# A change to a kernel

A Trainium2 kernel in raw Bass. Each change is traced through the code before it is run; then its result is given, and at the end why.

## The inputs

From the reference program:

~~~python
kernel_name = 'mk_gnn_resnorm_d2_gnn_r32_2594b8'
~~~

The reference program's inputs, by name, type and shape:

~~~text
x: float32 [3125, 16]
src: int32 [103125]
dst: int32 [103125]
edge_attr_13: float32 [103125, 13]
L0_gnn_W1: float32 [16, 16]
L0_gnn_b1: float32 [16]
L0_gnn_W2: float32 [16, 16]
L0_gnn_b2: float32 [16]
L1_gnn_fnet_w1: float32 [13, 32]
L1_gnn_fnet_b1: float32 [32]
L1_gnn_fnet_w2: float32 [32, 256]
L1_gnn_fnet_b2: float32 [256]
L1_gnn_gru_w_ih: float32 [48, 16]
L1_gnn_gru_w_hh: float32 [48, 16]
L1_gnn_gru_b_ih: float32 [48]
L1_gnn_gru_b_hh: float32 [48]
~~~

## The kernel

This version passes the check below. Parts that the changes do not touch are left out, as marked.

~~~python
import concourse.bass as bass
from concourse import mybir
from contextlib import ExitStack
# ... lines 4 to 19 stand in the diff
PAIRS = (PE_MAX + 1) // 2
KEYS, LOWS = 2, 13
EC = PE_MAX * P
WIN = 7
SLOTS = CH * WIN
SPAN = 64
BLK = 458
BLOCKS = 7
# ... lines 28 to 37 stand in the diff
def gnn_kernel(nc, x_in, xg_in, src_in, src_flat, dst_in, first_in, edge_t, w1_in, b1_in, gw1_in, gb1_in, gw2_in, gb2_in,
               w2_in, b2_in, wih_t, whh_in, bih_in, bhh_in, ident_in, iota_in, wide_in, twice_h, twice_l, slot_in, keys_in, out):
    f32, i32, bf16, f16 = mybir.dt.float32, mybir.dt.int32, mybir.dt.bfloat16, mybir.dt.float16
    ALU, ACT, AX = mybir.AluOpType, mybir.ActivationFunctionType, mybir.AxisListType
    ds = bass.ds
    ctx = ExitStack()
    with ctx:
        def sb(name, shape, dt=f32):
            return ctx.enter_context(nc.sbuf_tensor(name, shape, dt))
# ... lines 47 to 49 left out
        adj = arena[:, :].bitcast(bf16).rearrange("p (l n) -> p l n", n=AC)
        taken = [0]
        def carve(floats, parts=P):
            at = taken[0]
# ... lines 54 to 71 left out
        idx = [carve(POOL_MAX).bitcast(i32) for s in range(4)]
        wide = carve(ACCW)
        block_iota = carve(BLK)
        w2row = carve(FEAT * FEAT, HIDDEN)
        b2row = carve(FEAT * FEAT, 1)
        g_hidden = carve(HIDDEN)
        g_hidden_t = carve(P, HIDDEN)
        g_prod = carve(FEAT * FEAT).rearrange("p (i o) -> p i o", o=FEAT)
        g_msg = carve(FEAT)
# ... lines 81 to 119 stand in the diff
        gw2_blocks = sb("gw2_blocks", [P, GROUP * FEAT])
        gb = [sb("gb1", [P, FEAT]), sb("gb2", [P, FEAT])]
        wih = sb("wih", [FEAT, GATES])
        bih = sb("bih", [P, GATES])
        bhh = sb("bhh", [P, GATES])
        w2q = sb("w2q", [128, 4, FEAT])
        b2m = sb("b2m", [FEAT, FEAT])
        iota = sb("iota", [P, SPAN])
        iota_h = sb("iota_h", [P, 2 * P], bf16)
        iota_l = sb("iota_l", [P, 2 * LS * WIN], bf16)
        keys = sb("keys", [P, KEYS])
# ... lines 131 to 138 stand in the diff
        inv_deg = sb("inv_deg", [P, NT, 1])
        stat = sb("stat", [P, NT, 1])
        var = sb("var", [P, NT, 1])
        count = sb("count", [P, NT, 1])
        worst = sb("worst", [P, 8])
        flag_f = sb("flag_f", [1, 1])
# ... lines 145 to 159 stand in the diff
        w1_in_place = sem("w1_in_place")
        ones_set = sem("ones_set")
        edges_in = [sem(f"edges_in{s}") for s in range(2)]
# ... lines 163 to 171 left out
        adj_summed = sem("adj_summed")
        adj_kept = sem("adj_kept")
        tail_zero = sem("tail_zero")
        counted = sem("counted")
        mlp_done = sem("mlp_done")
        hidden_ready = sem("hidden_ready")
        hidden_stored = [sem(f"hidden_stored{s}") for s in range(2)]
# ... lines 179 to 197 left out
        gathered = [[sem(f"gathered{g}_{s}") for s in range(4)] for g in range(2)]
# ... lines 199 to 236 left out
        sqrt_in = sem("sqrt_in")
        sqrt_out = sem("sqrt_out")
# ... lines 239 to 244 stand in the diff
        GCN_BANKS = [(0, 0, 10), (1, 10, 20), (2, 20, NT)]
        GATE_BANKS = [(4, 0, 10), (5, 10, 20), (6, 20, NT)]
        def steps(eng, step):
            for c in range(6):
                step(c, c % 2, c % 4, c // 4 + 1)
            with nc.Fori(0, CHUNKS // 4 - 2, engines=[eng.engine], hint_back_edge=True) as i:
                for k in range(6, 10):
                    step(i * 4 + k, k % 2, k % 4, i + (k // 4 + 1))
            for c in range(CHUNKS - 4, CHUNKS):
                step(c, c % 2, c % 4, c // 4 + 1)
# ... lines 255 to 264 stand in the diff
        def pair_count(s, j):
            own = (CH - POOL_T[s] + 1) // 2
            return 1 if j // 2 < own - 1 else 1 + PAIRS - own
        def later(c, n):
            return not isinstance(c, int) or c >= n
        def within(c, ahead):
            return not isinstance(c, int) or c + ahead < CHUNKS
        block = ctx.enter_context(nc.Block())
        @block.sync
        def _(sp):
            sp.dma_start(dst_i, dst_in).then_inc(ints_in, 16)
            sp.dma_start(gidx[:, :], src_in).then_inc(ints_in, 16)
# ... lines 277 to 284 left out
            loads += [(gb[0][:, :], gb1_in.to_broadcast([P, FEAT])), (gb[1][:, :], gb2_in.to_broadcast([P, FEAT])),
                      (bih[:, :], bih_in.to_broadcast([P, GATES])), (bhh[:, :], bhh_in.to_broadcast([P, GATES]))]
            assert len(loads) == N_CONSTS + 1
            for to, what in loads:
                sp.dma_start(to, what).then_inc(consts_in, 16)
            sp.wait_ge(w1_zero, 1)
            for j in range(MLP_T):
                cols = slice(j * HIDDEN, (j + 1) * HIDDEN)
                sp.dma_start(w1_blocks[1 + j * EDGE_FEAT:1 + (j + 1) * EDGE_FEAT, cols], w1_in).then_inc(w1_in_place, 16)
                sp.dma_start(w1_blocks[0:1, cols], b1_in).then_inc(w1_in_place, 16)
            sp.wait_ge(ones_set, 1)
# ... lines 296 to 302 stand in the diff
                    sp.sem_inc(load_turn, 1)
                sp.dma_start(edges_sb[s][1:MLP_ROWS, :], edge_t[:, ds(c * (2 * P), 2 * P)]).then_inc(edges_in[s], 16)
                if later(c, 1):
                    store_hidden(c - 1, 1 - s)
# ... lines 307 to 313 stand in the diff
                    sp.sem_inc(load_turn, 1)
                w = (CH - POOL_T[r % 2]) * P
                sp.dma_start(key_row[r][:, 0:w], keys_flat[:, ds(c * (CH * P) + POOL_T[r % 2] * P, w)].to_broadcast([P, w])
                             ).then_inc(key_row_in[r], 16)
            def load_hidden(g, c, r):
                if later(c, 4):
                    sp.wait_ge(summed, c + (g * CHUNKS - 3))
                    sp.sem_inc(load_turn, 1)
                sp.dma_start(hidden_ring[r], hidden_dram[:, ds(c * CW, CW)]).then_inc(hidden_in[r], 16)
            for k in range(GCN1, GRU2 + 1):
# ... lines 324 to 326 left out
                if k == GCN1:
                    sp.dma_start(x0.rearrange("p t f -> p (t f)"), x_in).then_inc(x0_in, 16)
                    with sp.If(general < 1):
                        sp.dma_start(key_f.bitcast(i32), src_flat).then_inc(flat_in, 16)
                        sp.wait_ge(keys_made, 1)
                        sp.dma_start(key_p.bitcast(i32), src_in).then_inc(sources_in, 16)
                        sp.dma_start(keys_dram, key_f16).then_inc(keys_stored, 16)
                        sp.wait_ge(keys_stored, 16)
                    sp.nop()
# ... lines 336 to 343 stand in the diff
                                load_keys(g, c, c)
                                load_hidden(g, c, c)
                        def step(c, s, r, n):
                            if within(c, 2):
                                load_keys(g, c + 2, (r + 2) % 4)
                                load_hidden(g, c + 2, (r + 2) % 4)
                        steps(sp, step)
# ... lines 351 to 356 left out
                    with sp.Else():
                        with sp.Fori(0, TILES) as t:
                            sp.wait_ge(g_transposed, t + (1 + g * TILES))
                            sp.sem_inc(load_turn, 1)
                            sp.dma_start(g_hidden, hidden_dram[:, ds(t * HIDDEN, HIDDEN)]).then_inc(g_hidden_in[g], 16)
# ... lines 362 to 367 left out
        def _(pool):
            pool.wait_ge(flag_ready, 1)
            general = pool.value_load(flag_i[0:1, 0:1], min_val=0, max_val=1)
            for ph in range(GCN1, GRU2 + 1):
# ... lines 372 to 386 left out
                with pool.Else():
                    with pool.Fori(0, TILES) as t:
# ... lines 389 to 394 left out
                pool.nop()
        @block.scalar
# ... lines 397 to 414 stand in the diff
                nc.scalar.activation(turned[0:FEAT, 3 * P:4 * P], bank[0][0:FEAT, 3 * P:4 * P], ACT.Copy).then_inc(turned_kept, 1)
            def copy_window(g, c, s):
                if later(c, 2):
# ... lines 418 to 420 left out
                nc.scalar.activation(window[s], window_all[:, ds(c * SLOTS, SLOTS)], ACT.Copy).then_inc(window_copied, 1)
            def copy_sums(g, c, s):
                act.wait_ge(summed, c + (1 + g * CHUNKS))
                if later(c, 2):
                    act.wait_ge(slotted, c + (g * CHUNKS - 1))
                nc.scalar.activation(sums_sb[s], sum_bank[s][:, 0:TW], ACT.Copy)
                nc.scalar.activation(xsum_sb[s], sum_bank[s][0:FEAT, TW:TW + SLOTS], ACT.Copy).then_inc(sums_copied, 1)
            def copy_slots(g, c, s):
# ... lines 429 to 431 left out
                nc.scalar.activation(slots_sb[s], slot_bank[0:SLOTS, 0:FEAT], ACT.Copy).then_inc(slots_copied, 1)
            for ph in range(DEG, GRU2 + 1):
                g = ph - GRU1
                if ph >= GRU1:
                    keep_turned(2 + g)
                    act.wait_ge(gates_done, g + 1)
                    for k, (t0, t1) in enumerate(GROUPS):
                        b, c0 = (k + 1, 0) if k < 3 else (3, GROUP * GATES)
                        last = nc.scalar.activation(gate_h[:, t0:t1, :], bank[b][:, c0:c0 + (t1 - t0) * GATES]
                                                    .rearrange("p (t g) -> p t g", g=GATES), ACT.Copy)
# ... lines 442 to 452 stand in the diff
                            copy_sums(g, c, s)
                            if later(c, 1):
                                copy_slots(g, c - 1, 1 - s)
# ... lines 456 to 463 stand in the diff
                            nc.scalar.activation(g_hidden_t, bank[7][0:HIDDEN, 256:256 + P], ACT.Copy).then_inc(g_hidden_ready, 1)
                act.nop()
# ... lines 466 to 476 left out
        def _(dve):
            chained = [0, 0, 0]
            def link(ins):
                chained[0] += 1
                ins.then_inc(v_step, 1)
                dve.wait_ge(v_step, chained[0])
# ... lines 483 to 501 left out
            nc.vector.tensor_copy(first_f[0:CH, :], first_i[:, :])
            nc.vector.tensor_copy(dst_f, dst_i).then_inc(dst_ready, 1)
            link(nc.vector.tensor_copy(src_f, gidx[:, :]))
            def over_128(to, what, link):
                link(nc.vector.tensor_scalar(to, what, -63.5, 1.0 / P, ALU.add, ALU.mult))
                link(nc.vector.tensor_scalar(to, to, 12582912.0, None, ALU.add))
                link(nc.vector.tensor_scalar(to, to, -12582912.0, None, ALU.add))
            over_128(l_f, src_f, link)
            link(nc.vector.scalar_tensor_tensor(src_f, l_f, -float(P), src_f, ALU.mult, ALU.add))
# ... lines 511 to 523 stand in the diff
            nc.vector.tensor_reduce(worst[:, 0:1], rel_f, AX.X, ALU.max)
            link(nc.vector.tensor_reduce(worst[:, 1:2], rel_f, AX.X, ALU.min))
# ... lines 526 to 540 stand in the diff
            nc.vector.memset(carry_key[:, 0:1], 128.0)
            nc.vector.scalar_tensor_tensor(carry_key[:, 1:SUBS].rearrange("p (k o) -> p k o", o=1), behind, 32.0,
                                           l_f.rearrange("p (k j) -> p k j", j=SUB)[:, 0:SUBS - 1, SUB - 1:SUB], ALU.mult, ALU.add)
            nc.vector.tensor_reduce(worst[:, 6:7], src_f[:, 0:SUBS - 1], AX.X, ALU.min)
            link(nc.vector.tensor_copy(worst[:, 7:8], base_f[:, 0:1]))
            for k, bound, how in ((0, WIN, ALU.is_ge), (1, 0, ALU.is_lt), (2, W - WIN + 1, ALU.is_ge), (3, SPAN - WIN + 1, ALU.is_ge),
                                  (4, WIN + 1, ALU.is_ge), (5, 1, ALU.is_lt), (6, 0, ALU.is_lt), (7, 1, ALU.is_ge)):
                last = nc.vector.tensor_scalar(worst[:, k:k + 1], worst[:, k:k + 1], float(bound), None, how)
            link(last)
            nc.vector.tensor_reduce(stat[:, 0, :], worst[:, :], AX.X, ALU.max).then_inc(flags_sum, 1)
            dve.wait_ge(flags_sum, 2)
            link(nc.vector.tensor_scalar(flag_f[:, :], bank[7][0:1, 256:257], 0.5, None, ALU.is_ge))
            link(nc.vector.tensor_copy(flag_i[:, :], flag_f[:, :]))
            dve.nop().then_inc(flag_ready, 1)
            general = dve.value_load(flag_i[0:1, 0:1], min_val=0, max_val=1)
            dve.wait_ge(consts_in, 16 * (N_CONSTS + 1))
            dve.wait_ge(xw_done, 1)
            nc.vector.tensor_copy(slot_node[:, :], xw_bank[0:SLOTS, NT * FEAT:NT * FEAT + CHUNKS])
            nc.vector.tensor_copy(y[:, :, :], xw_bank[:, 0:NT * FEAT].rearrange("p (t f) -> p t f", f=FEAT))
# ... lines 560 to 582 stand in the diff
                    dve.wait_ge(added, c + g * CHUNKS)
                nodes = acc[:, ds(first, SPAN)]
                nc.vector.tensor_tensor(nodes, nodes, place_bank[0:FEAT, 0:SPAN], ALU.add).then_inc(added, 1)
            def take_idx(g, c, r, n):
                if later(c, 4):
                    dve.wait_ge(gathered[g][r], (n - 1) * (16 * POOL_T[r % 2]))
                nc.vector.tensor_copy(idx[r][:, 0:POOL_T[r % 2]], gidx[:, ds(c * CH, POOL_T[r % 2])]).then_inc(idx_ready, 1)
            def make_key_hot(g, c, s, r, n):
                dve.wait_ge(key_row_in[r], (n + g * SLOT_USES[r]) * 16)
                if later(c, 2):
# ... lines 593 to 597 left out
            def make_low(c, s):
                mine = CH - POOL_T[s]
                of = low_f[:, ds(c * CH + POOL_T[s], mine)].rearrange("p (j o) -> p j o", o=1)
                nc.vector.tensor_tensor(low_hot[:, ds(c * PE_MAX, mine), 0:LOWS], of.to_broadcast([P, mine, LOWS]),
                                        iota[:, 0:LOWS].rearrange("p (o b) -> p o b", o=1).to_broadcast([P, mine, LOWS]),
                                        ALU.is_equal).then_inc(low_ready, 1)
            def make_window(c):
                of = rel[:, ds(c * CH, CH)].rearrange("p (j o) -> p j o", o=1)
                nc.vector.tensor_tensor(window_all[:, ds(c * SLOTS, SLOTS)].rearrange("p (j n) -> p j n", n=WIN), of.to_broadcast([P, CH, WIN]),
                                        iota[:, 0:WIN].rearrange("p (o n) -> p o n", o=1).to_broadcast([P, CH, WIN]),
                                        ALU.is_equal).then_inc(window_ready, 1)
            def pick_low(g, c, s, r):
# ... lines 610 to 615 left out
                mine = CH - POOL_T[s]
# ... lines 617 to 625 left out
                nc.vector.tensor_reduce(xsrc[r][:, POOL_T[s]:CH, :], picked[:, 0:mine, :, :], AX.X, ALU.add).then_inc(xsrc_ready, 1)
            def split(of, to, left, made, link):
# ... lines 628 to 631 left out
                nc.vector.tensor_copy(to(2), left).then_inc(made, 1)
            def make_place(g, c, s):
                if later(c, 2):
                    dve.wait_ge(placed, c + (g * CHUNKS - 1))
                nc.vector.tensor_scalar(place[s], iota[0:SLOTS, 0:SPAN], slot_node[:, ds(c, 1)], None,
                                        ALU.is_equal).then_inc(place_ready, 1)
# ... lines 638 to 661 left out
            def general_tiles(ph):
                g = ph - GRU1
                with dve.Fori(0, TILES) as t:
                    dve.wait_ge(g_blocks, t + (1 + ph * TILES))
                    if ph > DEG:
                        nc.vector.tensor_copy(g_idx, gidx[:, ds(t, 1)]).then_inc(g_idx_ready, 1)
# ... lines 668 to 673 left out
                    if ph >= GRU1:
# ... lines 675 to 679 left out
                        nc.vector.tensor_reduce(g_msg, g_prod.rearrange("p i o -> p o i"), AX.X, ALU.add).then_inc(g_msg_ready, 1)
# ... lines 681 to 687 left out
            for ph in range(DEG, GRU2 + 1):
                g = ph - GRU1
                if ph >= GRU1:
                    by_feature = table_all.rearrange("p (a b) f -> p a f b", a=KEYS)
                    split(by_feature, lambda k: parts[:, k, :, :, :], picked[:, 0:KEYS, :, :], parts_ready, link)
                    link(nc.vector.memset(acc, 0.0))
                    dve.wait_ge(gates_kept, g + 1)
                    link(nc.vector.tensor_tensor(gate_h, gate_h, over_nodes(bhh[:, :], NT), ALU.add))
# ... lines 696 to 704 stand in the diff
                        split(table, lambda k: gcn_parts[:, :, k, :], z, gcn_parts_ready, link_fast)
                        if ph == GCN1:
                            dve.wait_ge(flat_in, 16)
                            link_fast(nc.vector.tensor_copy(key_f, key_f.bitcast(i32)))
                            over_128(key_p, key_f, link_fast)
                            link_fast(nc.vector.scalar_tensor_tensor(key_f, key_p, -float(P), key_f, ALU.mult, ALU.add))
                            link_fast(nc.vector.tensor_scalar(key_p, key_p, float(LOWS), float(P), ALU.is_ge, ALU.mult))
                            nc.vector.tensor_tensor(key_f16, key_f, key_p, ALU.add).then_inc(keys_made, 1)
                            dve.wait_ge(sources_in, 16)
                            link_fast(nc.vector.tensor_copy(key_p, key_p.bitcast(i32)))
# ... lines 715 to 722 left out
                    else:
                        def step(c, s, r, n):
                            if within(c, 2):
                                make_key_hot(g, c + 2, s, (r + 2) % 4, n + (r + 2) // 4)
                            if later(c, 3):
                                add_placed(g, c - 3, 1 - s, window_first(c - 3))
                            if within(c, 3):
                                take_idx(g, c + 3, (r + 3) % 4, n + (r + 3) // 4)
                            widen(g, c, s, r, n)
                            if later(c, 1):
                                make_place(g, c - 1, 1 - s)
                            if within(c, 1):
                                if g == 0:
                                    make_low(c + 1, 1 - s)
                                    make_window(c + 1)
                                pick_low(g, c + 1, 1 - s, (r + 1) % 4)
# ... lines 739 to 748 left out
                        for c, first in [(c, window_first(c)) for c in range(CHUNKS - 3, CHUNKS)]:
                            add_placed(g, c, c % 2, first)
                        dve.wait_ge(added, (g + 1) * CHUNKS)
                        dve.nop().then_inc(node_free, 1)
                        if g == 0:
                            for c in range(3):
                                dve.wait_ge(gathered[0][c], SLOT_USES[c] * 16 * POOL_T[c % 2])
                                take_idx(1, c, c, 1)
                            make_key_hot(1, 0, 0, 0, 1)
# ... lines 758 to 764 stand in the diff
                    dve.nop().then_inc(node_free if ph >= GRU1 else g_node_free, 1)
                    if ph == DEG:
                        dve.wait_ge(counted, 1)
                        link_general(nc.vector.tensor_copy(count[:, :, :], count_bank[:, 0:NT * FEAT].rearrange("p (t f) -> p t f", f=FEAT)[:, :, 0:1]))
                    elif ph <= GCN2:
                        dve.wait_ge(counted, ph + 1)
                        link_general(nc.vector.tensor_copy(y[:, :, :], bank[7][:, 0:NT * FEAT].rearrange("p (t f) -> p t f", f=FEAT)))
                link(dve.nop())
                if ph == DEG:
# ... lines 774 to 824 left out
                        nc.vector.tensor_copy(y[:, :, :], z).then_inc(out_ready, 1)
        @block.tensor
# ... lines 827 to 833 stand in the diff
            pe.wait_ge(consts_in, 16 * (N_CONSTS + 1))
            mm(xw_bank[0:SLOTS, NT * FEAT:NT * FEAT + CHUNKS], slot_matrix, first_f[:, :], start=True, stop=True)
            def by_groups(to, weights, width):
                for k, (t0, t1) in enumerate(GROUPS):
                    n = (t1 - t0) * FEAT
                    last = mm(to(k, (t1 - t0) * width), turned[0:n, k * P:(k + 1) * P], weights[0:n, 0:(t1 - t0) * width],
                              start=True, stop=True)
                return last
            def turn_groups(of):
# ... lines 843 to 847 left out
            by_groups(lambda k, w: xw_bank[:, k * GW:k * GW + w], gw1_blocks, FEAT).then_inc(xw_done, 1)
            pe.wait_ge(flags_sum, 1)
            mm(bank[7][0:1, 256:257], stat[:, 0, :], ones[:, 0:1], start=True, stop=True).then_inc(flags_sum, 1)
            pe.wait_ge(flag_ready, 1)
            general = pe.value_load(flag_i[0:1, 0:1], min_val=0, max_val=1)
            pe.wait_ge(ones_set, 1)
            pe.wait_ge(w1_in_place, 16 * 2 * MLP_T)
            def edge_mlp(c, s, h):
                last = mm(mlp_bank[s][:, h * MLP_T * HIDDEN:(h + 1) * MLP_T * HIDDEN], edges_sb[s][:, h * P:(h + 1) * P],
                          w1_blocks[:, :], start=True, stop=True)
                if h == 1:
                    last.then_inc(mlp_done, 1)
            def edges_alone(c, s, m):
                pe.wait_ge(edges_in[s], m * 16)
                if later(c, 2):
                    pe.wait_ge(hidden_ready, c - 1)
# ... lines 864 to 896 stand in the diff
                    for t in range(t0, t1):
                        at = (t - t0) * 3 * FEAT
                        for l in range(NT):
                            last = mm(bank[b][:, at:at + 3 * FEAT], adj[:, l, t * P:(t + 1) * P], gcn_parts[:, l, :, :],
                                      start=(l == 0), stop=(l == NT - 1))
                    last.then_inc(gcn_done, 1)
            def pick(g, c, s):
                pe.wait_ge(key_hot_ready, c + (1 + g * CHUNKS))
                for j in range(CH - POOL_T[s]):
                    if j % 2 == 0 and later(c, 1):
                        pe.wait_ge(picked_low, pairs_until(g, c) + (j // 2 + 1 - PAIRS))
                    to = pick_bank[j // 2][:, (j % 2) * LOWS * FEAT:(j % 2 + 1) * LOWS * FEAT]
# ... lines 909 to 931 left out
            def slot_sums(g, c, s):
# ... lines 933 to 935 left out
                to = slot_bank[0:SLOTS, 0:FEAT]
# ... lines 937 to 939 left out
                mm(to, xsum_sb[s], b2m[:, :], start=False, stop=True).then_inc(slotted, 1)
            def place_slots(g, c, s):
# ... lines 942 to 945 left out
                mm(place_bank[0:FEAT, 0:SPAN], slots_sb[s], place[s], start=True, stop=True).then_inc(placed, 1)
            def general_tiles(ph):
                g = ph - GRU1
                with pe.Fori(0, TILES) as t:
                    if ph >= GRU1:
                        pe.wait_ge(g_prod_ready, t + (1 + g * TILES))
                        pe.wait_ge(g_hidden_in[g], t * 16 + 16)
                        mm(bank[7][0:HIDDEN, 256:256 + P], g_hidden, ident[:, :], start=True, stop=True).then_inc(g_transposed, 1)
                        pe.wait_ge(g_hidden_ready, t + (1 + g * TILES))
                        weights = bank[7][:, 0:FEAT * FEAT]
                        mm(weights, g_hidden_t, w2row, start=True, stop=False).then_inc(g_weights_begun, 1)
                        pe.wait_ge(g_weights_begun, t + (1 + g * TILES))
                        mm(weights, ones[0:1, :], b2row, start=False, stop=True).then_inc(g_weights, 1)
# ... lines 959 to 967 left out
            for ph in range(DEG, GRU2 + 1):
# ... lines 969 to 977 left out
                with pe.If(general < 1):
                    if ph == DEG:
                        steps_of_two(pe, adjacency)
                        pe.wait_ge(tail_zero, 1)
# ... lines 982 to 986 left out
                    else:
                        def step(c, s, r, n):
                            if within(c, 1):
                                pick(g, c + 1, 1 - s)
                            window_sums(g, c, s, r, n)
                            if later(c, 1):
                                slot_sums(g, c - 1, 1 - s)
                            if later(c, 2):
                                place_slots(g, c - 2, s)
# ... lines 996 to 998 left out
                        steps(pe, step)
                        place_slots(g, CHUNKS - 2, 0)
                        slot_sums(g, CHUNKS - 1, 1)
                        place_slots(g, CHUNKS - 1, 1)
# ... lines 1003 to 1009 stand in the diff
                    if ph < GRU1:
                        pe.wait_ge(g_node_free, ph + 1)
                        for t in range(NT):
                            last = mm(bank[7][:, t * FEAT:(t + 1) * FEAT], acc[:, t * P:(t + 1) * P], ident[0:FEAT, 0:FEAT],
# ... lines 1014 to 1016 left out
                if ph == GCN1:
# ... lines 1018 to 1020 left out
                    by_groups(lambda k, w: bank[1][:, k * GW:k * GW + w], gw2_blocks, FEAT).then_inc(weighed, 1)
# ... lines 1022 to 1028 left out
def kernel(**inputs):
# ... lines 1030 to 1034 left out
    def turned(name, shape):
        return np.ascontiguousarray(np.asarray(inputs[name]).reshape(shape).T)
    def padded(a, rows):
        full = np.zeros((rows,) + a.shape[1:], a.dtype)
        full[0:a.shape[0]] = a
        return full
    def diagonal(block, times):
        full = np.zeros((times, block.shape[0], times, block.shape[1]), block.dtype)
        for k in range(times):
            full[k, :, k, :] = block
        return full.reshape(times * block.shape[0], times * block.shape[1])
# ... lines 1046 to 1062 stand in the diff
        "w2": flat("L1_gnn_fnet_w2", (HIDDEN, FEAT * FEAT)), "b2": flat("L1_gnn_fnet_b2", (1, FEAT * FEAT)),
        "wih_t": turned("L1_gnn_gru_w_ih", (GATES, FEAT)), "whh": diagonal(turned("L1_gnn_gru_w_hh", (GATES, FEAT)), GROUP),
        "bih": flat("L1_gnn_gru_b_ih", (1, GATES)), "bhh": flat("L1_gnn_gru_b_hh", (1, GATES)),
        "ident": np.eye(P, dtype=np.float32),
        "iota": np.tile(np.arange(SPAN, dtype=np.float32), (P, 1)),
        "wide": np.tile(np.arange(BLK, dtype=np.float32), (P, 1)),
        "twice_h": np.tile(np.arange(P).repeat(2).astype(bf), (P, 1)),
        "twice_l": np.tile(np.arange(LS * WIN).repeat(2).astype(bf), (P, 1)),
        "slot_matrix": slot_matrix.astype(np.float32),
# ... lines 1072 to 1081 left out
~~~

## The check

Each version is built for the chip and then run in the instruction-level simulator with its race detector on. The run must end, and the outputs must be finite and agree with the reference within bounds. A version can fail by a data race, a semaphore race, a deadlock, NaN or inf, wrong values, a read of memory that it has not written, or a refusal by the build. The simulator fills memory that was never written with NaN and refuses most reads of bytes that still belong to an earlier tile. The race detector takes semaphore waits and drains, with what follows from them, as order. Queue order serves between TensorE's matmuls and transposes, except in the row-tile case below; on another engine it does not order a compute instruction's write after an earlier compute instruction's read, whatever the distance. It also counts as data races, when nothing orders them, two engines on one PSUM bank and 32-partition quadrant, reads included; two matmuls from different row tiles of one tiling mode into one bank and quadrant; and two Pool instructions in which different Q7 cores both read or both write the same 16 partitions, the cores being counted from each operand's start partition. A wait on an engine's compute instruction covers its earlier compute instructions. Most reads of SBUF or PSUM bytes last written under another tensor's name are refused, padding included.

## Change 1, to the kernel above

~~~diff
--- before.py
+++ after.py
@@ -4,16 +4,20 @@
 NODES, FEAT, EDGES, EDGE_FEAT, HIDDEN = 3125, 16, 103125, 13, 32
 P = 128
 NT = 25
+ALL = 816
+PADS = ALL * P - EDGES
+FAR = NODES + -(-PADS // P)
+ECH = 12
+ECHUNKS = ALL // ECH
+SUB = 3
+SUBS = ALL // SUB
+PER = ECH // SUB
 TILES = 812
-PADS = TILES * P - EDGES
 CH = 14
 CHUNKS = TILES // CH
-SUB = 7
-SUBS = TILES // SUB
 LS = NT + 1
 AC = NT * P
-W = 39
-HALF = LS // 2
+W = 18
 POOL_T = (6, 6)
 PE_MAX = CH - min(POOL_T)
 POOL_MAX = max(POOL_T)
@@ -28,10 +32,11 @@
 ACCW = BLK * BLOCKS
 GATES = 3 * FEAT
 CW = CH * HIDDEN
+EW = ECH * HIDDEN
 QW = WIN * 4
 TW = CH * QW
 XW = CH * WIN * FEAT
-MLP_T = 7
+MLP_T = 6
 MLP_ROWS = 1 + MLP_T * EDGE_FEAT
 GROUP = 8
 DEG, GCN1, GCN2, GRU1, GRU2 = range(5)
@@ -81,39 +86,40 @@
         g_x = carve(FEAT)
         g_idx = carve(1).bitcast(i32)
         assert taken[0] <= LS * AC // 2
-        HOT_H, HOT_L = CH * P // 2, CH * LS * WIN // 2
-        rings = sb("rings", [P, 2 * (HOT_H + HOT_L)])
+        HOT_H, HOT_L = ECH * P // 2, ECH * LS * WIN // 2
+        rings = sb("rings", [P, 5 * ALL + GROUP * FEAT + SLOTS])
         hot_h = [rings[:, s * HOT_H:(s + 1) * HOT_H].bitcast(bf16).rearrange("p (j h e) -> p j h e", h=P, e=2) for s in range(2)]
         hot_l = [rings[:, 2 * HOT_H + s * HOT_L:2 * HOT_H + (s + 1) * HOT_L].bitcast(bf16)
                  .rearrange("p (j m e) -> p j m e", m=LS * WIN, e=2) for s in range(2)]
-        dst_f, src_f, l_f, rel_f, base_f = (rings[:, k * TILES:(k + 1) * TILES] for k in range(5))
-        gw1_blocks = rings[:, 5 * TILES:5 * TILES + GROUP * FEAT]
-        slot_matrix = rings[0:CH + 1, 5 * TILES + GROUP * FEAT:5 * TILES + GROUP * FEAT + SLOTS]
-        key_f, key_p = rings[:, 0:TILES], rings[:, TILES:2 * TILES]
-        whh_blocks = rings[:, TILES:TILES + GROUP * GATES]
-        at = 2 * TILES
-        low_f = rings[:, at:at + TILES // 2].bitcast(bf16)
-        key_f16 = rings[:, at + TILES // 2:at + TILES].bitcast(f16)
-        at += TILES
+        dst_f, src_f, l_f, rel_f, base_f = (rings[:, k * ALL:(k + 1) * ALL] for k in range(5))
+        gw1_blocks = rings[:, 5 * ALL:5 * ALL + GROUP * FEAT]
+        slot_matrix = rings[0:CH + 1, 5 * ALL + GROUP * FEAT:5 * ALL + GROUP * FEAT + SLOTS]
+        key_f, key_p = rings[:, 0:ALL], rings[:, ALL:2 * ALL]
+        whh_blocks = rings[:, ALL:ALL + GROUP * GATES]
+        at = 2 * ALL
+        low_f = rings[:, at:at + ALL // 2].bitcast(bf16)
+        key_f16 = rings[:, at + ALL // 2:at + ALL].bitcast(f16)
+        at += ALL
         x0, z = (rings[:, at + k * NT * FEAT:at + (k + 1) * NT * FEAT].rearrange("p (t f) -> p t f", f=FEAT) for k in range(2))
         at += 2 * NT * FEAT
         table_all = rings[:, at:at + KEYS * LOWS * FEAT].rearrange("p (t f) -> p t f", f=FEAT)
         table = table_all[:, 0:NT, :]
         at += KEYS * LOWS * FEAT
         parts_all = rings[:, at:at + 3 * KEYS * LOWS * FEAT // 2].bitcast(bf16)
-        assert at + 3 * KEYS * LOWS * FEAT // 2 <= 2 * (HOT_H + HOT_L)
+        assert max(at + 3 * KEYS * LOWS * FEAT // 2, 2 * (HOT_H + HOT_L)) <= 5 * ALL + GROUP * FEAT + SLOTS
         parts = parts_all.rearrange("p (k a f b) -> p k a f b", k=3, a=KEYS, f=FEAT)
         gcn_parts = parts_all[:, 0:NT * 3 * FEAT].rearrange("p (t k f) -> p t k f", k=3, f=FEAT)
-        carry = [sb(f"carry{s}", [P, 2, LS], bf16) for s in range(2)]
-        gidx = sb("gidx", [P, TILES], i32)
-        src_h = sb("src_h", [P, TILES], bf16)
-        key_ln = sb("key_ln", [P, TILES], bf16)
-        rel = sb("rel", [P, TILES], bf16)
+        carry = [sb(f"carry{s}", [P, PER, LS], bf16) for s in range(2)]
+        gidx = sb("gidx", [P, ALL], i32)
+        src_h = sb("src_h", [P, ALL], bf16)
+        key_ln = sb("key_ln", [P, ALL], bf16)
+        rel = sb("rel", [P, ALL], bf16)
         carry_key = sb("carry_key", [P, SUBS], bf16)
         edges_sb = [sb(f"edges_sb{s}", [MLP_ROWS, 2 * P]) for s in range(2)]
         w1_blocks = sb("w1_blocks", [MLP_ROWS, MLP_T * HIDDEN])
-        fresh = sb("fresh", [P, 2, CW])
-        dst_i = fresh[:, :, :].rearrange("p s w -> p (s w)")[:, 0:TILES].bitcast(i32)
+        fresh_all = sb("fresh", [P, max(2 * EW, ALL)])
+        fresh = [fresh_all[:, s * EW:(s + 1) * EW] for s in range(2)]
+        dst_i = fresh_all[:, 0:ALL].bitcast(i32)
         turned = sb("turned", [P, 4 * P])
         y = sb("y", [P, NT, FEAT])
         ident = sb("ident", [P, P])
@@ -131,8 +137,7 @@
         slot_node = sb("slot_node", [SLOTS, CHUNKS])
         first_f = sb("first_f", [CH + 1, CHUNKS])
         first_i = sb("first_i", [CH, CHUNKS], i32)
-        offs = sb("offs", [P, SUBS * 8], i32)
-        sub_offs = offs[0:1, :].rearrange("p (k j) -> p k j", j=8)
+        offs = sb("offs", [P, SUBS * 2], i32)
         ones = sb("ones", [P, P])
         ones_half = sb("ones_half", [P, 1], bf16)
         dinv = sb("dinv", [P, NT, 1])
@@ -145,15 +150,14 @@
         flag_i = sb("flag_i", [1, 1], i32)
         psum = [ctx.enter_context(nc.psum_tensor(f"psum{i}", [128, 1024], f32)) for i in range(4)]
         bank = [psum[i // 2][:, (i % 2) * 512:(i % 2) * 512 + 512] for i in range(8)]
-        adj_sum = [psum[k][:, :].rearrange("p (b w) -> p b w", b=2)[:, :, 0:HALF * W].rearrange("p b (l n) -> p b l n", n=W)
-                   for k in range(2)]
+        adj_sum = [bank[u][:, 0:LS * W].rearrange("p (l n) -> p l n", n=W) for u in range(PER)]
         mlp_bank, base_bank, xw_bank, count_bank = bank[4:6], bank[4:6], bank[6], bank[7]
         sum_bank, slot_bank, place_bank, pick_bank = bank[0:2], bank[2], bank[3], bank[4:8]
         tables = [None] + [nc.dram_tensor(f"table_dram{k}", [P, NT * FEAT], f32).ap() for k in range(1, 5)]
         rows = [None] + [t.rearrange("p (t f) -> (p t) f", f=FEAT) for t in tables[1:]]
-        keys_dram = nc.dram_tensor("keys_dram", [P, TILES], f16).ap()
+        keys_dram = nc.dram_tensor("keys_dram", [P, ALL], f16).ap()
         keys_flat = keys_dram.rearrange("(o p) t -> o (p t)", o=1)
-        hidden_dram = nc.dram_tensor("hidden_dram", [P, TILES * HIDDEN], f32).ap()
+        hidden_dram = nc.dram_tensor("hidden_dram", [P, ALL * HIDDEN], f32).ap()
         ints_in = sem("ints_in")
         consts_in = sem("consts_in")
         w1_zero = sem("w1_zero")
@@ -239,6 +243,7 @@
         out_ready = sem("out_ready")
         out_stored = sem("out_stored")
         N_CONSTS = 21
+        SORTED = "the general path is taken unless the nodes of every sub-chunk lie in order and within its columns"
         SLOT_USES = [len(range(r, CHUNKS, 4)) for r in range(4)]
         ROOTS = (DEG, GCN2, GRU2)
         GROUPS = [(g * GROUP, min((g + 1) * GROUP, NT)) for g in range(4)]
@@ -255,10 +260,10 @@
         def steps_of_two(eng, step):
             for c in range(2):
                 step(c, c, 1)
-            with nc.Fori(0, CHUNKS // 2 - 2, engines=[eng.engine], hint_back_edge=True) as i:
+            with nc.Fori(0, ECHUNKS // 2 - 2, engines=[eng.engine], hint_back_edge=True) as i:
                 for k in range(2, 4):
                     step(i * 2 + k, k % 2, i + 2)
-            for c in range(CHUNKS - 2, CHUNKS):
+            for c in range(ECHUNKS - 2, ECHUNKS):
                 step(c, c % 2, c // 2 + 1)
         def pairs_until(g, c):
             return c * PAIRS + g * (CHUNKS * PAIRS)
@@ -296,7 +301,7 @@
             def store_hidden(c, s):
                 sp.wait_ge(hidden_ready, c + 1)
                 sp.sem_inc(load_turn, 1)
-                sp.dma_start(hidden_dram[:, ds(c * CW, CW)], fresh[:, s, :]).then_inc(hidden_stored[s], 16)
+                sp.dma_start(hidden_dram[:, ds(c * EW, EW)], fresh[s]).then_inc(hidden_stored[s], 16)
             def edge_step(c, s, m):
                 if later(c, 2):
                     sp.wait_ge(mlp_done, c - 1)
@@ -307,7 +312,7 @@
             sp.wait_ge(flag_ready, 1)
             general = sp.value_load(flag_i[0:1, 0:1], min_val=0, max_val=1)
             steps_of_two(sp, edge_step)
-            store_hidden(CHUNKS - 1, 1)
+            store_hidden(ECHUNKS - 1, 1)
             def load_keys(g, c, r):
                 if later(c, 4):
                     sp.wait_ge(key_hot_ready, c + (g * CHUNKS - 3))
@@ -336,8 +341,8 @@
                 if k == GCN2:
                     sp.dma_start(whh_blocks, whh_in).then_inc(whh_in_place, 16)
                 if k >= GRU1:
-                    sp.wait_ge(hidden_stored[0], 16 * (CHUNKS // 2))
-                    sp.wait_ge(hidden_stored[1], 16 * (CHUNKS // 2))
+                    sp.wait_ge(hidden_stored[0], 16 * (ECHUNKS // 2))
+                    sp.wait_ge(hidden_stored[1], 16 * (ECHUNKS // 2))
                     with sp.If(general < 1):
                         if g == 0:
                             for c in range(2):
@@ -397,18 +402,15 @@
         def _(act):
             act.wait_ge(flag_ready, 1)
             general = act.value_load(flag_i[0:1, 0:1], min_val=0, max_val=1)
-            def relu_hidden(c, s, m):
-                act.wait_ge(mlp_done, c + 1)
-                if later(c, 2):
-                    act.wait_ge(hidden_stored[s], m * 16 - 16)
-                nc.scalar.activation(fresh[:, s, :], mlp_bank[s][:, 0:CW], ACT.Relu).then_inc(hidden_ready, 1)
-            def keep_adjacency(k, b):
-                act.wait_ge(adj_summed, k + 1)
-                if later(k, 1):
-                    act.wait_ge(adj_kept, k)
-                first = act.value_load(offs[0:1, ds(k * 8 + 7, 1)], min_val=0, max_val=AC - W)
-                nc.scalar.activation(adj[:, :, ds(first, W)].rearrange("p (b l) n -> p b l n", b=2), adj_sum[b], ACT.Copy
-                                     ).then_inc(adj_kept, 1)
+            def keep_adjacency(c, s, m):
+                _, first = nc.values_load_multi_w_load_instructions(
+                    offs[32:33, ds(c * PER, PER)], engines=[act.engine], min_val=0, max_val=AC - W,
+                    skip_runtime_bounds_check_because=SORTED)
+                for u in range(PER):
+                    act.wait_ge(adj_summed, c * PER + (u + 1))
+                    if later(c, 1) or u > 0:
+                        act.wait_ge(adj_kept, c * PER + u)
+                    nc.scalar.activation(adj[:, :, ds(first[u], W)], adj_sum[u], ACT.Copy).then_inc(adj_kept, 1)
             def keep_turned(n):
                 act.wait_ge(turned_done, n)
                 nc.scalar.activation(turned[:, 0:3 * P], bank[0][:, 0:3 * P], ACT.Copy)
@@ -442,11 +444,7 @@
                     last.then_inc(gates_kept, 1)
                 with act.If(general < 1):
                     if ph == DEG:
-                        def step(c, s, m):
-                            for h in range(2):
-                                keep_adjacency(c * 2 + h, h)
-                            relu_hidden(c, s, m)
-                        steps_of_two(act, step)
+                        steps_of_two(act, keep_adjacency)
                     elif ph >= GRU1:
                         def step(c, s, r, n):
                             copy_window(g, c, s)
@@ -456,8 +454,6 @@
                         steps(act, step)
                         copy_slots(g, CHUNKS - 1, 1)
                 with act.Else():
-                    if ph == DEG:
-                        steps_of_two(act, relu_hidden)
                     if ph >= GRU1:
                         with act.Fori(0, TILES) as t:
                             act.wait_ge(g_transposed, t + (2 + g * TILES))
@@ -511,13 +507,14 @@
             nc.vector.tensor_copy(src_h[:, :], src_f)
             nc.vector.scalar_tensor_tensor(gidx[:, :], src_f, float(NT), l_f, ALU.mult, ALU.add)
             dve.wait_ge(bases_ready, 1)
-            half = TILES // 2
+            half = ALL // 2
             for b in range(2):
                 last = nc.vector.tensor_copy(base_f[:, b * half:(b + 1) * half], base_bank[b][:, 0:half])
             link(last)
-            nc.vector.tensor_copy(offs[32:33, 0:CHUNKS].rearrange("p (c o) -> p c o", o=1),
-                                  base_f[32:33, :].rearrange("p (c j) -> p c j", j=CH)[:, :, 0:1])
-            nc.vector.tensor_copy(sub_offs[:, :, 7:8], base_f[0:1, :].rearrange("p (k j) -> p k j", j=SUB)[:, :, 0:1])
+            nc.vector.tensor_copy(offs[64:65, 0:CHUNKS].rearrange("p (c o) -> p c o", o=1),
+                                  base_f[64:65, 0:TILES].rearrange("p (c j) -> p c j", j=CH)[:, :, 0:1])
+            nc.vector.tensor_copy(offs[32:33, 0:SUBS].rearrange("p (k o) -> p k o", o=1),
+                                  base_f[32:33, :].rearrange("p (k j) -> p k j", j=SUB)[:, :, 0:1])
             link(nc.vector.tensor_tensor(rel_f, dst_f, base_f, ALU.subtract))
             nc.vector.tensor_copy(rel[:, :], rel_f)
             nc.vector.scalar_tensor_tensor(key_ln[:, :], l_f, float(WIN), rel_f, ALU.mult, ALU.add)
@@ -526,15 +523,16 @@
             base_k = base_f.rearrange("p (k j) -> p k j", j=SUB)
             link(nc.vector.tensor_tensor(src_f.rearrange("p (k j) -> p k j", j=SUB), base_k,
                                          base_k[:, :, 0:1].to_broadcast([P, SUBS, SUB]), ALU.subtract))
-            nc.vector.tensor_copy(sub_offs[:, :, 0:SUB], src_f[0:1, :].rearrange("p (k j) -> p k j", j=SUB))
+            nc.vector.tensor_copy(offs[0:1, :].rearrange("p (k j) -> p k j", j=SUB - 1),
+                                  src_f[0:1, :].rearrange("p (k j) -> p k j", j=SUB)[:, :, 1:SUB])
             link(nc.vector.tensor_reduce(worst[:, 2:3], src_f, AX.X, ALU.max))
-            base_c = base_f.rearrange("p (c j) -> p c j", j=CH)
-            link(nc.vector.tensor_tensor(src_f.rearrange("p (c j) -> p c j", j=CH), base_c,
+            base_c = base_f[:, 0:TILES].rearrange("p (c j) -> p c j", j=CH)
+            link(nc.vector.tensor_tensor(src_f[:, 0:TILES].rearrange("p (c j) -> p c j", j=CH), base_c,
                                          base_c[:, :, 0:1].to_broadcast([P, CHUNKS, CH]), ALU.subtract))
-            nc.vector.tensor_reduce(worst[:, 3:4], src_f, AX.X, ALU.max)
-            link(nc.vector.tensor_tensor(rel_f[:, 0:TILES - 1], base_f[:, 1:TILES], base_f[:, 0:TILES - 1], ALU.subtract))
-            nc.vector.tensor_reduce(worst[:, 4:5], rel_f[:, 0:TILES - 1], AX.X, ALU.max)
-            link(nc.vector.tensor_reduce(worst[:, 5:6], rel_f[:, 0:TILES - 1], AX.X, ALU.min))
+            nc.vector.tensor_reduce(worst[:, 3:4], src_f[:, 0:TILES], AX.X, ALU.max)
+            link(nc.vector.tensor_tensor(rel_f[:, 0:ALL - 1], base_f[:, 1:ALL], base_f[:, 0:ALL - 1], ALU.subtract))
+            nc.vector.tensor_reduce(worst[:, 4:5], rel_f[:, 0:ALL - 1], AX.X, ALU.max)
+            link(nc.vector.tensor_reduce(worst[:, 5:6], rel_f[:, 0:ALL - 1], AX.X, ALU.min))
             behind = src_f[:, 0:SUBS - 1].rearrange("p (k o) -> p k o", o=1)
             link(nc.vector.tensor_tensor(behind, base_k[:, 1:SUBS, 0:1],
                                          dst_f.rearrange("p (k j) -> p k j", j=SUB)[:, 0:SUBS - 1, SUB - 1:SUB], ALU.subtract))
@@ -560,23 +558,32 @@
             iota_h2 = iota_h[:, :].rearrange("p (o h e) -> p o h e", o=1, e=2)
             iota_l2 = iota_l[:, :].rearrange("p (o m e) -> p o m e", o=1, e=2)
             def of_two(row, c):
-                return row[:, ds(c * CH, CH)].rearrange("p (j o e) -> p j o e", o=1, e=2)
+                return row[:, ds(c * ECH, ECH)].rearrange("p (j o e) -> p j o e", o=1, e=2)
             def make_hot(c, s, m):
                 if later(c, 2):
                     dve.wait_ge(hot_freed, c - 1)
-                pairs, in_l = CH // 2, NT * WIN
+                pairs, in_l = ECH // 2, NT * WIN
                 nc.vector.tensor_tensor(hot_h[s], iota_h2.to_broadcast([P, pairs, P, 2]),
                                         of_two(src_h, c).to_broadcast([P, pairs, P, 2]), ALU.is_equal)
                 nc.vector.tensor_tensor(hot_l[s][:, :, 0:in_l, :], iota_l2[:, :, 0:in_l, :].to_broadcast([P, pairs, in_l, 2]),
                                         of_two(key_ln, c).to_broadcast([P, pairs, in_l, 2]), ALU.is_equal)
                 nc.vector.tensor_tensor(hot_l[s][:, :, in_l:LS * WIN, :], iota_l2[:, :, 0:WIN, :].to_broadcast([P, pairs, WIN, 2]),
                                         of_two(rel, c).to_broadcast([P, pairs, WIN, 2]), ALU.is_equal)
-                mine = carry_key[:, ds(c * 2, 2)].rearrange("p (k o) -> p k o", o=1)
-                nc.vector.tensor_tensor(carry[s][:, :, 0:NT], mine.to_broadcast([P, 2, NT]),
-                                        iota[:, 0:NT].rearrange("p (o l) -> p o l", o=1).to_broadcast([P, 2, NT]), ALU.is_equal)
+                mine = carry_key[:, ds(c * PER, PER)].rearrange("p (k o) -> p k o", o=1)
+                nc.vector.tensor_tensor(carry[s][:, :, 0:NT], mine.to_broadcast([P, PER, NT]),
+                                        iota[:, 0:NT].rearrange("p (o l) -> p o l", o=1).to_broadcast([P, PER, NT]), ALU.is_equal)
                 nc.vector.tensor_scalar(carry[s][:, :, NT:LS], mine, float(NT), None, ALU.is_lt).then_inc(hot_ready, 1)
+            def relu_hidden(c, s, m):
+                dve.wait_ge(mlp_done, c + 1)
+                if later(c, 2):
+                    dve.wait_ge(hidden_stored[s], m * 16 - 16)
+                nc.vector.tensor_scalar(fresh[s], mlp_bank[s][:, 0:EW], 0.0, None, ALU.max).then_inc(hidden_ready, 1)
+            def edge_step(c, s, m):
+                make_hot(c, s, m)
+                if later(c, 1):
+                    relu_hidden(c - 1, 1 - s, m + s - 1)
             def window_first(c):
-                return dve.value_load(offs[32:33, ds(c, 1)], min_val=0, max_val=AC - 1)
+                return dve.value_load(offs[64:65, ds(c, 1)], min_val=0, max_val=AC - 1)
             def add_placed(g, c, s, first):
                 dve.wait_ge(placed, c + (1 + g * CHUNKS))
                 if later(c, 1):
@@ -696,9 +703,10 @@
                     link(nc.vector.tensor_tensor(gate_h[:, :, 0:32], gate_h[:, :, 0:32], over_nodes(bih[:, 0:32], NT), ALU.add))
                 with dve.If(general < 1):
                     if ph == DEG:
-                        steps_of_two(dve, make_hot)
+                        steps_of_two(dve, edge_step)
+                        relu_hidden(ECHUNKS - 1, 1, ECHUNKS // 2)
                         dve.wait_ge(adj_kept, SUBS)
-                        nc.vector.memset(adj[:, :, NODES + 7:AC], 0.0).then_inc(tail_zero, 1)
+                        nc.vector.memset(adj[:, :, FAR:AC], 0.0).then_inc(tail_zero, 1)
                         dve.wait_ge(counted, 1)
                         link_fast(nc.vector.tensor_copy(count[:, :, :], count_bank[:, 0:NT].rearrange("p (t o) -> p t o", o=1)))
                     elif ph <= GCN2:
@@ -758,7 +766,7 @@
                             make_key_hot(1, 1, 1, 1, 1)
                 with dve.Else():
                     if ph == DEG:
-                        dve.wait_ge(mlp_done, CHUNKS)
+                        steps_of_two(dve, relu_hidden)
                     if ph < GRU1:
                         link_general(nc.vector.memset(acc, 0.0))
                     general_tiles(ph)
@@ -827,7 +835,7 @@
         def _(pe):
             mm = nc.tensor.matmul
             pe.wait_ge(dst_ready, 1)
-            half = TILES // 2
+            half = ALL // 2
             for b in range(2):
                 last = mm(base_bank[b][:, 0:half], ones[0:1, :], dst_f[0:1, b * half:(b + 1) * half], start=True, stop=True)
             last.then_inc(bases_ready, 1)
@@ -864,33 +872,27 @@
                 for h in range(2):
                     edge_mlp(c, s, h)
             def adjacency(c, s, m):
+                _, at = nc.values_load_multi_w_load_instructions(
+                    offs[0:1, ds(c * (PER * 2), PER * 2)], engines=[pe.engine], min_val=0, max_val=W - WIN,
+                    skip_runtime_bounds_check_because=SORTED)
                 pe.wait_ge(hot_ready, c + 1)
-                for h in range(2):
+                for u in range(PER):
                     if later(c, 1):
-                        pe.wait_ge(adj_kept, c * 2 + (h - 1))
-                    behind = hot_h[1 - s][:, CH // 2 - 1, :, 1] if h == 0 else hot_h[s][:, SUB // 2, :, 0]
-                    first = isinstance(c, int) and c == 0 and h == 0
+                        pe.wait_ge(adj_kept, c * PER + (u + 1 - PER))
+                    first = isinstance(c, int) and c == 0 and u == 0
                     if not first:
-                        for b in range(2):
-                            last = mm(adj_sum[h][:, b, :, 0:1], behind, carry[s][:, h, b * HALF:(b + 1) * HALF],
-                                      start=True, stop=False, skip_group_check=True)
-                        if h == 0:
+                        behind = hot_h[1 - s][:, ECH // 2 - 1, :, 1] if u == 0 else hot_h[s][:, (u * SUB - 1) // 2, :, (u * SUB - 1) % 2]
+                        last = mm(adj_sum[u][:, :, 0:1], behind, carry[s][:, u, :], start=True, stop=False, skip_group_check=True)
+                        if u == 0:
                             last.then_inc(hot_freed, 1)
-                    _, at = nc.values_load_multi_w_load_instructions(
-                        offs[0:1, ds(c * 16 + h * 8, SUB)], engines=[pe.engine], min_val=0, max_val=W - WIN)
                     for j in range(SUB):
-                        tile = h * SUB + j
-                        for b in range(2):
-                            rows_of = hot_l[s][:, tile // 2, b * HALF * WIN:(b + 1) * HALF * WIN, tile % 2]
-                            last = mm(adj_sum[h][:, b, :, ds(at[j], WIN)], hot_h[s][:, tile // 2, :, tile % 2],
-                                      rows_of.rearrange("p (l n) -> p l n", n=WIN),
-                                      start=(first and j == 0), stop=(j == SUB - 1), skip_group_check=True)
+                        tile = u * SUB + j
+                        to = adj_sum[u][:, :, 0:WIN] if j == 0 else adj_sum[u][:, :, ds(at[u * 2 + j - 1], WIN)]
+                        last = mm(to, hot_h[s][:, tile // 2, :, tile % 2],
+                                  hot_l[s][:, tile // 2, :, tile % 2].rearrange("p (l n) -> p l n", n=WIN),
+                                  start=(first and j == 0), stop=(j == SUB - 1), skip_group_check=True)
                     last.then_inc(adj_summed, 1)
-                    if h == 0:
-                        pe.wait_ge(edges_in[s], m * 16)
-                        if later(c, 2):
-                            pe.wait_ge(hidden_ready, c - 1)
-                    edge_mlp(c, s, h)
+                edges_alone(c, s, m)
             def convolve(ph):
                 pe.wait_ge(gcn_parts_ready, ph)
                 for b, t0, t1 in GCN_BANKS:
@@ -1003,7 +1005,7 @@
                 with pe.Else():
                     if ph == DEG:
                         steps_of_two(pe, edges_alone)
-                        pe.wait_ge(hidden_ready, CHUNKS)
+                        pe.wait_ge(hidden_ready, ECHUNKS)
                     if ph >= GRU1:
                         pe.wait_ge(gates_kept, g + 1)
                     general_tiles(ph)
@@ -1046,17 +1048,17 @@
     bf = mybir.dt.np(mybir.dt.bfloat16)
     slot_matrix = np.concatenate([np.kron(np.eye(CH), np.ones((1, WIN))), np.tile(np.arange(WIN), (1, CH))])
     slot_matrix[0] -= 1
-    src = padded(np.asarray(inputs["src"]), TILES * P)
+    src = padded(np.asarray(inputs["src"]), ALL * P)
     dst = np.concatenate([np.asarray(inputs["dst"]), (NODES + np.arange(PADS) // P).astype(np.asarray(inputs["dst"]).dtype)])
     x = padded(np.asarray(inputs["x"]), NT * P).reshape(NT, P, FEAT)
-    edges = padded(np.asarray(inputs["edge_attr_13"]), TILES * P).reshape(CHUNKS, 2, MLP_T, P, EDGE_FEAT)
+    edges = padded(np.asarray(inputs["edge_attr_13"]), ALL * P).reshape(ECHUNKS, 2, MLP_T, P, EDGE_FEAT)
     arrays = {
         "x": np.ascontiguousarray(x.transpose(1, 0, 2)).reshape(P, NT * FEAT),
         "xg": np.ascontiguousarray(padded(x, 4 * GROUP).reshape(4, GROUP, P, FEAT).transpose(1, 3, 0, 2)).reshape(P, 4 * P),
-        "src": np.ascontiguousarray(src.reshape(TILES, P).T), "src_flat": src.reshape(P, TILES),
-        "dst": np.ascontiguousarray(dst.reshape(TILES, P).T),
-        "first": np.ascontiguousarray(dst[::P].reshape(CHUNKS, CH).T),
-        "edge_t": np.ascontiguousarray(edges.transpose(2, 4, 0, 1, 3)).reshape(MLP_T * EDGE_FEAT, CHUNKS * 2 * P),
+        "src": np.ascontiguousarray(src.reshape(ALL, P).T), "src_flat": src.reshape(P, ALL),
+        "dst": np.ascontiguousarray(dst.reshape(ALL, P).T),
+        "first": np.ascontiguousarray(dst[:TILES * P:P].reshape(CHUNKS, CH).T),
+        "edge_t": np.ascontiguousarray(edges.transpose(2, 4, 0, 1, 3)).reshape(MLP_T * EDGE_FEAT, ECHUNKS * 2 * P),
         "w1": flat("L1_gnn_fnet_w1", (EDGE_FEAT, HIDDEN)), "b1": flat("L1_gnn_fnet_b1", (1, HIDDEN)),
         "gw1": diagonal(flat("L0_gnn_W1", (FEAT, FEAT)), GROUP), "gb1": flat("L0_gnn_b1", (1, FEAT)),
         "gw2": diagonal(flat("L0_gnn_W2", (FEAT, FEAT)), GROUP), "gb2": flat("L0_gnn_b2", (1, FEAT)),
~~~

### Trace

1. The diff in order.
- Constants: `ALL = 816`, `PADS = 1323`, `FAR = 3136`, `ECH = 12`, `ECHUNKS = 68`, `SUB = 3`, `SUBS = 272`, `PER = 4`, `W = 18`, `EW = 384`, `MLP_T = 6`, `MLP_ROWS = 79`. `TILES = 812`, `CHUNKS = 58` stay.
- `rings` gets 4306 floats; its views use `ALL`. `carry`, `gidx`, `src_h`, `key_ln`, `rel`, `fresh_all` and `offs` are resized.
- `adj_sum` becomes four one-bank windows, banks 0 to 3. `keys_dram` and `hidden_dram` grow.
- `steps_of_two` runs over `ECHUNKS`; SP stores `EW` columns.
- ACT keeps only the adjacency copies, with bases from `offs` row 32. Relu moves to DVE.
- DVE prep: `offs` rows 0, 32 and 64. `make_hot` uses `ECH` and `PER`. The tail memset starts at `FAR`.
- PE: four sub-chunks, then `edges_alone`. The host arrays are padded to `ALL`.

2. Space in `rings`. `HOT_H` = 12*128/2 = 768 and `HOT_L` = 12*182/2 = 1092, so the rings need 3720. The later views reach 1632 + 816 + 800 + 416 + 624 = 4288. Prep needs 4080 + 128 + 98 = 4306, which is the width. Old width was 4340. `fresh` falls from 896 to 816 floats and `offs` from 928 to 544; the other growth is a few floats each. Total SBUF shrinks.

3. PSUM. `LS * W` = 26*18 = 468, within 512. `base_bank` takes 408 columns, and `mlp_bank` 384. All matmul outputs stay in one bank. The carry matmul writes 26 columns, a tile matmul 26*7 = 182, matching its moving operand.

4. Padding. Tile 805 starts at edge 103040; pads start at 103125. Tile 806 begins at pad 43, node 3125, and each later tile is one node further; tile 815 begins at 3134. The last pad is 1322//128 = 10, node 3135, so `FAR` = 3136 is right. Every base step there is 1, so flag 5 (`< 1`) is not raised by pads. The last sub-chunk starts at tile 813, node 3132; 3132 + 18 = 3150, below 3200.

5. Does a window of 18 cover each sub-chunk? `worst[:, 2]` sends the kernel to the general path when an offset is at least `W - WIN + 1` = 12. Otherwise offset 11 + 7 = 18 fits. The next base is at most last offset + 7, so no column between sub-chunks is missed. The average is 3.9 nodes per tile, offset about 8 at the third tile, so the fast path stays likely, and the other path is also valid.

6. Stale columns. With offset 8, columns 15 to 17 of each row in a bank are not written by that sub-chunk, yet ACT copies all 18. The next base is higher, so its 18 columns overwrite them; after the last one `memset(adj[:, :, FAR:AC], 0.0)` does. On first use the bytes in banks 0 to 3 need a writer or tolerance. The old window of 39 with offset about 23 + 7 left the same kind of columns in the same four banks. Any line that fills them lies in the left-out DVE part, so this remains a residual risk rather than a finding.

7. PSUM flags. Except for the very first sub-chunk, the carry matmul with `start=True` clears the bank's bits on all quadrants; tile matmuls then overwrite clear columns and add to column 0. The Trainium skill's PSUM page gives exactly that behaviour for `first_mm`. The first sub-chunk uses `start` on tile 0 instead. Only one group is open per bank, so no group clears another's bits.

8. `behind`. u=0 reads pair 5, half 1 of the other ring, tile 11. u=1 reads tile 2 as (1, 0), u=2 tile 5 as (2, 1), u=3 tile 8 as (4, 0). All are right. `carry_key` for sub-chunk k is 32*(base - last dst) + l; `c * PER` picks the four. Flag 5 restricts a node to two adjacent tiles, so carrying one tile suffices.

9. `offs`. Row 0 holds 272*2 = 544 entries, j = 1, 2; `at[u * 2 + j - 1]` for j = 1, 2 gives 2u and 2u+1. Row 32 holds 272 bases; ACT reads `c * 4` onwards, last 268..271. Row 64 holds 58 chunk bases; `window_first` reads row 64. Inputs come from the same partitions, filled by the ones matmul. The writes precede `flag_ready` through later `link` waits. Does the second write of `src_f` race the copy to `offs`? The linked reduction between them covers the earlier copy.

10. Bank reuse. Sub-chunk k = 4c+u reuses the bank of k-4 and needs `adj_kept` >= k-3; the code waits `c * PER + (u + 1 - PER)`, the same. For c=1, u=0 that is 1; for c=67, u=3, 268. ACT waits `adj_summed` k+1, then its own `adj_kept` k, ordering overlapping writes. DVE waits for 272 before the memset.

11. `hot_freed`. PE increments at the u=0 carry of chunk c >= 1, giving c. `make_hot(c)` waits c-1, i.e. chunk c-1's carry is over, which also follows all of chunk c-2's matmuls. The ring it overwrites is that of c-2. This closes.

12. Relu on DVE, counts. `relu_hidden(c - 1, 1 - s, m + s - 1)`: c=1 gives (0, 0, 1); c=2 gives (1, 1, 1); c=3 gives (2, 0, 2). At c=2 in the loop the index is an expression, so `later` holds and the wait is for 1*16-16 = 0, met at once. c=67 gives (66, 0, 34), and the closing call is (67, 1, 34), waiting for 33*16: stores of 1, 3..65 are 33. SP later waits 16*34 on each, matching 68 stores.

13. Is there a cycle? DVE at c: `make_hot(c)` needs PE's first carry of c-1, which needs `hot_ready` c and `edges_alone(c-2)`, which needs `hidden_ready` c-3, done at DVE step c-2. Then relu(c-1) needs `mlp_done` c, after adjacency(c-1), needing only ACT and `edges_in`. SP step c-1 loads those edges after `mlp_done` c-2 and before storing c-2. Relu(c-1) needs the store of c-3, made in SP step c-2 after relu(c-3). No cycle.

14. Banks 4 and 5. PE writes bank s for chunk c after `hidden_ready` c-1, the relu of c-2. DVE reads the other bank meanwhile. Before chunk 0, `flag_ready` follows the DVE reads of `base_bank`. `dst_i` in `fresh_all` is read long before the first relu, with links between.

15. General branch. DVE runs `steps_of_two(dve, relu_hidden)`, PE `edges_alone`, then waits 68. ACT's DEG branch is empty, as its GCN branches already were. `hidden_ready` has one incrementing engine.

16. Hidden layout. Two halves of 6*32 make 384 columns at `c * EW`, so tile t is at 32t; GRU loads of 448 at `c * CW` are tiles 14c on, up to 812. `src.reshape(P, ALL)` keeps edge order flat, so `keys_flat` indexing stays right. `first` has 812 entries, 58 by 14. Edge rows are 6*13 = 78, matching `[1:79]`.

17. Builder risk: the multi-value load brings 8 registers on PE, against 7 before, and 4 on ACT. The keyword `skip_runtime_bounds_check_because` is new and its acceptance is not shown by printed lines. Bounds 11 and 3182 agree with the slices.

18. No fault was found. The riskiest access is the four-bank `adj_sum` reuse and copy, closed by `pe.wait_ge(adj_kept, c * PER + (u + 1 - PER))` and the overwriting windows. Unseen first-fill lines and the builder keyword leave some doubt. The forecast is a pass.

Verdict before the run: it passes the check (chance of passing: 85 in 100).

### Result

The version passed the check. It also gave the right result on a Trainium2 chip.

## Why change 1 passed

A near version deadlocked:

~~~text
DeadlockException: Deadlock detected!
simulate(): machine quiescent with 6 timeline(s) still parked — deadlock:
  Core 0: DVE waits for SP, SP waits for DVE.
  The program has branches, so an instruction said to be still to come may never run.
  Core 0: DVE is stuck at I-2110 (TensorScalarPtr, kernel.py:580): hidden_stored1 (Sem123) is 0 and must be >= 16. SP I-131 (DMACopy, kernel.py:304) would add 16, but comes 2 instructions after I-126, where SP is stuck; 2 more instructions would add to it.
[cut]
~~~

From that version to this one:

~~~diff
--- before.py
+++ after.py
@@ -582,5 +582,5 @@
                 make_hot(c, s, m)
                 if later(c, 1):
-                    relu_hidden(c - 1, 1 - s, m - s)
+                    relu_hidden(c - 1, 1 - s, m + s - 1)
             def window_first(c):
                 return dve.value_load(offs[64:65, ds(c, 1)], min_val=0, max_val=AC - 1)
~~~

The riskiest part is the relu moved onto DVE, which now runs one chunk late inside `edge_step`. It needs the use count of the earlier chunk, while `m` belongs to chunk c. `relu_hidden(c - 1, 1 - s, m + s - 1)` supplies it. At c=1 it gives 1 for chunk 0, at c=2 it gives 1 for chunk 1, and at c=3 it gives 2 for chunk 2. In the `Fori` the index is an expression, so `later(c, 2)` holds even for chunk 1. The wait is then 1*16-16 = 0, already met.

The near version passed `m - s`. At c=2 (s=0, m=2) this asks for `hidden_stored[1]` >= 16 before chunk 1's relu. Only the store of chunk 1 could first raise that semaphore, and `sp.wait_ge(hidden_ready, c + 1)` holds it until hidden_ready is 2, which that relu must bring. The message shows this: `hidden_stored1` is 0 and must be >= 16, SP's I-131 would add 16 but SP is stuck at I-126, likely that wait.

At c=3 `m - s` gives 1, a wait for 0 where chunk 2 needs chunk 0's store (16). That missing order was not run. The rule comes from the code's counts, and the message confirms the cycle.

The trace in hindsight. The forecast was right. Step 12 decided it: it worked the near version's failing trip (c=2) and found the wait 0; step 13 found no cycle.

False steps. Step 2, "the other growth is a few floats each": `carry_key` grows from 116 to 272 bf16, 78 floats, and the two `carry` tensors by 52 floats together; the total still shrinks. Step 7, "add to column 0": tile matmuls also add wherever their 7-column windows overlap. Step 13, "hidden_ready c-3, done at DVE step c-2": that count ends with relu(c-4), made at step c-3, so there is more slack. Step 13 also says that `mlp_done` c needs "only ACT and `edges_in`": `adjacency(c - 1)` waits for `hot_ready` c, and `edges_alone` of chunk c-1 for `hidden_ready` c-2. DVE brings both before relu(c-1), so no cycle follows.

Step 6 rested on left-out lines for the first fill of banks 0 to 3, step 17 on a guess about the builder keyword. The pass settles both for the check, and the chip's result was right.

To carry over. When a step is moved one chunk late in a software pipeline over two buffers, recompute its buffer-use count for both parities, including the first loop trip, where a symbolic index makes every `later` guard true.
